# A change to a kernel

A Trainium2 kernel in raw Bass. Each change is traced through the code before it is run; then its result is given, and at the end why.

## The inputs

From the reference program:

~~~python
kernel_name = 'mk_perceiver_d1_seqx_r4_4e488f'
~~~

The reference program's inputs, by name, type and shape:

~~~text
x: float32 [64, 32, 256]
ctx_768: float32 [64, 257, 192]
mask_BxS_bf1: bool [64, 32]
mask_BxS2_bf1: bool [64, 257]
L0_xattn_Wq: float32 [256, 128]
L0_xattn_Wk: float32 [192, 128]
L0_xattn_Wv: float32 [192, 256]
L0_xattn_W_film_in: float32 [256, 512]
L0_xattn_b_film_in: float32 [512]
L0_xattn_W_film_out: float32 [256, 512]
L0_xattn_b_film_out: float32 [512]
L0_xattn_g_norm_in: float32 [256]
L0_xattn_b_norm_in: float32 [256]
L0_xattn_g_norm_out: float32 [256]
L0_xattn_b_norm_out: float32 [256]
L0_xattn_g_ffn: float32 [256]
L0_xattn_b_ffn: float32 [256]
L0_xattn_W1: float32 [256, 1024]
L0_xattn_b1: float32 [1024]
L0_xattn_W2: float32 [1024, 256]
L0_xattn_b2: float32 [256]
L0_xattn_log_dt: float32 [256]
L0_xattn_A_re: float32 [256, 64]
L0_xattn_A_im: float32 [256, 64]
L0_xattn_C_re: float32 [256, 64]
L0_xattn_C_im: float32 [256, 64]
L0_xattn_D_skip: float32 [256]
L0_xattn_mod_gate: float32 []
L0_attn_wq: float32 [256, 256]
L0_attn_wk: float32 [256, 256]
L0_attn_wv: float32 [256, 256]
L0_attn_wo: float32 [256, 256]
L0_ffn_w1: float32 [8, 256, 128]
L0_ffn_b1: float32 [8, 128]
L0_ffn_w2: float32 [8, 128, 256]
L0_ffn_b2: float32 [8, 256]
L0_ffn_centroids: float32 [8, 256]
L0_ffn_w_route: float32 [8, 256]
~~~

## The kernel

This version passes the check below. Parts that the changes do not touch are left out, as marked.

~~~python
from contextlib import ExitStack
import numpy as np
import concourse.bass as bass
from concourse import mybir
from concourse.alu_op_type import AluOpType as ALU
F32 = mybir.dt.float32
I32 = mybir.dt.int32
U8 = mybir.dt.uint8
BF16 = mybir.dt.bfloat16
ACT = mybir.ActivationFunctionType
AXX = mybir.AxisListType.X
ET = mybir.EngineType
NB, T, D = 64, 32, 256
G, DV = 257, 192
H, DH = 4, 32
TOPK, NS = 32, 64
HID, NE = 1024, 8
BT = 128 // T
NF = 3 * T
# ... lines 20 to 31 left out
N_FIRST = 4
class Tile:
    def __init__(self, n):
        self.n, self.p = n, n % 2
    def count(self, per, more):
        v = per * self.n + more
        return v if v > 0 else None
    def half(self, per, more):
        v = per * (self.n // 2) + more
        return v if v > 0 else None
def wait(eng, sem, value):
    if value is not None:
        eng.wait_ge(sem, value)
def build(nc, d, out):
    with ExitStack() as ctx:
        def sb(name, shape, dt=F32):
            return ctx.enter_context(nc.sbuf_tensor(name, shape, dt))
        def pb(name):
            return ctx.enter_context(nc.psum_tensor(name, [128, 512], F32))
        def sem(name):
            return ctx.enter_context(nc.semaphore(name))
        mask_dram = nc.dram_tensor("mask_scratch", [NT, BT * G], BF16, kind="Internal").ap()
        any_dram = nc.dram_tensor("any_scratch", [NB, 1], F32, kind="Internal").ap()
# ... lines 55 to 63 left out
        dft_k = cols[:, 224:320]
        hot = cols[:, 320:383]
# ... lines 66 to 69 left out
        mgate = cols[:, 403:404]
        row64 = cols[:, 404:405]
# ... lines 72 to 74 left out
        film1 = sb("film1", [128, 4 * D])
        film2 = sb("film2", [65, 4 * D])
# ... lines 77 to 86 left out
        dft_y = sb("dft_y", [NF, T])
        kern_f = sb("kern_f", [NF, D])
# ... lines 89 to 92 left out
        ctx_l = [sb(f"ctx_l{i}", [128, DV]) for i in range(2)]
# ... lines 94 to 97 left out
        ang = sb("ang", [128, T, D])
        flat = {"ang": ang[:, :, :].rearrange("p a b -> p (a b)")}
        at = {"ang": 0}
        def over(buf, *shape):
            n = int(np.prod(shape))
            v = flat[buf][:, at[buf]:at[buf] + n]
            at[buf] += n
            assert v.shape[1] == n
            if len(shape) == 1:
                return v
            if len(shape) == 2:
                return v.rearrange("p (a b) -> p a b", a=shape[0])
            return v.rearrange("p (a b c) -> p a b c", a=shape[0], b=shape[1])
        xln = [sb(f"xln{i}", [128, D]) for i in range(3)]
        xhat = [sb(f"xhat{i}", [128, D]) for i in range(3)]
        xT = [sb(f"xT{i}", [128, 2, 128]) for i in range(2)]
# ... lines 114 to 120 left out
        am = sb("am", [128, G])
        qk2 = [sb(f"qk2_{i}", [128, BT // 2, H, T]) for i in range(2)]
        top = sb("top", [128, BT, TOPK])
# ... lines 124 to 127 left out
        wsel = sb("wsel", [128, BT, T])
        amT = sb("amT", [128, 2, 128])
# ... lines 130 to 136 stand in the diff
        xt_b = over("ang", D)
        hn = over("ang", D)
        hT = over("ang", D)
        act1 = over("ang", HID // 128, 128)
        xt2 = over("ang", D)
        u_c = over("ang", D)
# ... lines 143 to 187 left out
        kern_t = sb("kern_t", [128, 2, D])
        one0 = sb("one0", [1, T + 2 * D + 65])
# ... lines 190 to 192 left out
        wff = sb("wff", [128, 2, 4 * D])
        brow = had[0:1, :, :].rearrange("p a b -> p (a b)")
        film_t = sb("film_t", [128, D])
        awqk = e_w1[:, 0, :].rearrange("p (a b) -> p a b", a=2)
        wvT = e_w1[:, 1, 0:2 * DV + 2].rearrange("p (a b) -> p a b", a=2)
# ... lines 198 to 202 left out
        valid = prob[0:NB, 1, :]
        vm = sb("vm", [NB, G], BF16)
        anyv = sb("anyv", [NB, 3])
# ... lines 206 to 209 left out
        BB = ctx.enter_context(nc.psum_tensor("BB", [128, 2, 512], F32))
        PC = ctx.enter_context(nc.psum_tensor("PC", [128, 2, 512], F32))
        B0, B1, PA, C0 = BB[:, 0, :], BB[:, 1, :], PC[:, 0, :], PC[:, 1, :]
        D0, D1 = pb("D0"), pb("D1")
# ... lines 214 to 221 left out
        chains = {n: sem("self_" + n) for n in "tm g0 g1 g2 g3 len top taken u xhat best y gate bn2 bn3 pT".split()}
# ... lines 223 to 225 left out
        ld_xT = [sem("ld_xT0"), sem("ld_xT1")]
        st_out = [sem("st_out0"), sem("st_out1")]
        LD_CENT, LD_K, LD_FILM, LD_ROWS, LD_W, LD_W2, N_CTX, N_CN = 16 * 3, 16 * 2, 16 * 4, 16 * 2, 16 * 5, 16 * 3, 16 * 4, 16 * 2
# ... lines 229 to 235 left out
        N_FILLS = 12
        block = ctx.enter_context(nc.Block())
        @block.sync
        def _(sp):
            def load(dst, src, to):
                sp.dma_start(dst, src).then_inc(s[to], 16)
            def contexts(a):
                at = ld_ctx[a.p]
# ... lines 244 to 248 left out
            def rest(a):
                at = ld_cn[a.p]
                sp.dma_start(ctx_n[a.p][:, :, :, :], d["ctx_n"][a.n]).then_inc(at, 16)
                sp.dma_start(ctx_l[a.p][:, :], d["ctx_l"][a.n]).then_inc(at, 16)
            def tokens(k):
                sp.dma_start(x_all[:, 4 * k:4 * k + 4, :], d["x"][:, 4 * k:4 * k + 4, :]).then_inc(ld_x[k], 16)
            def queries(a):
                wait(sp, s["qT_mm"], a.count(1, -1))
                sp.dma_start(xT[a.p][:, :, :], d["xT"][a.n]).then_inc(ld_xT[a.p], 16)
            def step(a, dd):
                if a:
                    if a.n + 1 < NT:
                        queries(Tile(a.n + 1))
                    wait(sp, s["z_v"], a.count(1, -1))
# ... lines 263 to 265 left out
                if dd:
                    wait(sp, s["fin_g"], dd.count(1, 1))
                    sp.dma_start(out[dd.n], out_sb[dd.p][:, :]).then_inc(st_out[dd.p], 16)
# ... lines 269 to 271 left out
            sp.dma_start(xT[0][:, :, :], d["xT"][0]).then_inc(ld_xT[0], 16)
            tokens(0)
            load(c2[:, :, :], d["c2"], "ld_c")
            sp.wait_ge(s["setup_v"], 1)
            load(mask_dram.rearrange("a (b g) -> (a b) g", b=BT), vm[:, :], "scratch_out")
            contexts(Tile(0))
            load(rep[:, :, :], d["rep"], "ld_cent")
# ... lines 279 to 309 stand in the diff
            sp.wait_ge(s["qkw_mm"], 1)
            load(e_w1[:, :, :], d["e_w1"], "ld_w2")
            sp.wait_ge(s["setup_prod"], 4)
            load(w2, d["W2"], "ld_w2")
            load(e_w2, d["e_w2"], "ld_w2")
            for n in range(1, NT + 3):
                step(Tile(n + 1) if n + 1 < NT else None, Tile(n - 3) if n >= 3 else None)
            for p in range(2):
                sp.wait_ge(st_out[p], 16 * NT // 2)
        @block.gpsimd
        def _(pool):
            ts, tt = nc.gpsimd.tensor_scalar, nc.gpsimd.tensor_tensor
            count = [0]
            def link(ins):
                ins.then_inc(s["chain_g"], 1)
                count[0] += 1
                pool.wait_ge(s["chain_g"], count[0])
# ... lines 327 to 336 left out
            def norm_inputs(t):
                wait(pool, s["xt_v"], t.count(1, -2))
                ts(xln[t.n % 3][:, :], x_all[:, t.n, :], mean_x[:, t.n, 0:1], rs_x[:, 0, t.n:t.n + 1], ALU.subtract, ALU.mult).then_inc(s["xln_g"], 1)
                wait(pool, s["xf_v"], t.count(1, -2))
                ts(xhat[t.n % 3][:, :], x_all[:, t.n, :], mean_x[:, t.n, 0:1], rs_x[:, 1, t.n:t.n + 1], ALU.subtract, ALU.mult).then_inc(chains["xhat"], 1)
# ... lines 342 to 377 left out
            ts(vm[:, :], valid, MASKED, -MASKED, ALU.mult, ALU.add).then_inc(s["setup_v"], 1)
# ... lines 379 to 381 left out
            tt(a_abs[:, 0, :], a_abs[:, 0, :], a_abs[:, 1, :], ALU.add).then_inc(s["a_sq"], 1)
            def roots(first, last):
                n = last - first
                v, y = var_x[:, :, first:last], rs_x[:, :, first:last]
                h, t, m = (b[:, 0:2 * n].rearrange("p (a b) -> p a b", a=2) for b in (nw_h, nw_t, mhalf))
                link(ts(v[:, 0, :], mean_x[:, first:last, 1], EPS, None, ALU.add))
                link(ts(v[:, 1, :], mean_x[:, first:last, 1], 1.0 + EPS, EPS * EPS, ALU.mult, ALU.add))
                ts(h, v, -0.5, None, ALU.mult)
                link(tt(y, v, m, ALU.pow))
                link(tt(t, y, y, ALU.mult))
# ... lines 392 to 397 stand in the diff
            tt(o1, c2[:, :, :], pairs(are), ALU.mult)
            link(tt(o2, c2[:, :, :], pairs(aim), ALU.mult))
# ... lines 400 to 407 stand in the diff
            norm_inputs(Tile(0))
            pool.wait_ge(s["ld_cent"], LD_CENT)
            pool.wait_ge(s["ld_any"], 16)
            link(nc.gpsimd.tensor_copy(text_m[:, :], tm8[:, :]))
            link(ts(text_m[:, :], text_m[:, :], 1.0 / H, None, ALU.mult))
            link(tt(text_m[:, :], text_m[:, :], anyb[:, :], ALU.mult))
# ... lines 414 to 420 stand in the diff
                    ins = tt(f[0:n, 0:D], f[0:n, 0:D], gin[0:n, :], ALU.mult)
                    if n == 128:
                        link(ins)
                ins.then_inc(s["film_g"], 1)
            def centroids():
                pool.wait_ge(s["cent_ss"], 1)
                link(ts(cent_s[:, :], cent_s[:, :], TINY, None, ALU.max))
# ... lines 428 to 434 stand in the diff
                    ins.then_inc(chains[name], 1)
                    k[0] += 1
                    wait(pool, chains[name], tile.count(n, k[0]))
# ... lines 438 to 458 left out
            def result(t):
                wait(pool, s["acc_v"], t.count(NE + 1, NE + 1))
                wait(pool, st_out[t.p], t.half(16, 0))
                nc.gpsimd.tensor_tensor(out_sb[t.p][:, :], acc[0][:, :], acc[1][:, :], ALU.add).then_inc(s["fin_g"], 1)
            def step(a, b, c, dd):
                following = next_tile(a)
                def weights(t, q):
                    wait(pool, chains["tm"], t.count(1, 1))
                    wait(pool, s["rsum_v"], t.count(2, q + 1))
                    wait(pool, s["am_mm"], t.count(1, 0))
                    for k in (2 * q, 2 * q + 1):
# ... lines 470 to 475 stand in the diff
                if dd and dd.n > 0:
                    result(Tile(dd.n - 1))
                if c:
                    wait(pool, s["x1_v"], c.count(1, 0))
# ... lines 480 to 486 stand in the diff
                    roots(a.n + 2, (8, NT)[a.n // 4])
                if b:
                    norm(0, b)
                    wait(pool, s["hT_mm"], b.count(1, 1))
                    nc.gpsimd.tensor_tensor(xt_b[:, :], xt[:, :], b2[:, :], ALU.add).then_inc(s["xtb_g"], 1)
# ... lines 492 to 503 left out
        def _(act):
            A = nc.scalar.activation
            def copy(dst, src, done):
                A(dst, src, ACT.Copy).then_inc(s[done], 1)
# ... lines 508 to 515 left out
            def keyed(a, low=BB, first=D):
                wait(act, s["qk_mm"], a.count(1, 1))
                wait(act, s["sc_mm"], a.count(4, -4))
                for h, banks, shift in ((2, PC, 0), (0, low, first)):
                    if banks is BB:
                        wait(act, s["had_v"], a.count(2, -3))
                    for dst, at, n in ((qk1[a.p], 0, BT), (qk2[a.p], 128, BT // 2)):
                        ins = A(dst[:, :, h:h + 2, :].rearrange("p b h t -> p h b t"),
                                banks[:, :, shift + at:shift + at + T * n].rearrange("p h (b t) -> p h b t", b=n), ACT.Copy)
                    ins.then_inc(s["qk_a"], 1)
            def exps(a, q):
                for k in range(2):
                    wait(act, s["mr1_v"], a.count(4, 2 * q + k + 1))
                    A(expo[:, 2 * q + k, :], S[k][:, 0:G], ACT.Exp, bias=nmax[:, 2 * q + k:2 * q + k + 1], scale=srs[:, a.n, 2 * q + k:2 * q + k + 1]).then_inc(s["exp_a"], 1)
# ... lines 530 to 538 stand in the diff
                    wait(act, s["lg_mm"], one(dd))
                    copy(dots[:, :], D0[:, D:D + 2 * NE], "dots_a")
                if b:
                    wait(act, s["am_mm"], one(b))
                    copy(am[:, :], PA[:, 0:G], "am_a")
                    wait(act, s["amT_mm"], one(b))
                    copy(amT[:, :, :].rearrange("p a b -> p (a b)"), PA[:, 0:256], "amT_a")
# ... lines 546 to 552 stand in the diff
                    A(e_d[:, :], logit[:, :], ACT.Exp, bias=nbest[:, :]).then_inc(s["ed_a"], 1)
                if b:
# ... lines 555 to 560 stand in the diff
                    copy(gateT[0:NE, :], PA[0:NE, 0:128], "gT_a")
                    gelus(act2, 1, D0, e_b1, "e1b_mm", "g2b_a", dd)
                if following:
                    keyed(following)
# ... lines 565 to 572 left out
                if c:
# ... lines 574 to 577 left out
                    A(p_c[:, :], C0[:, D:D + T], ACT.Exp, bias=nmax_c[:, :], accum_out=sum_c[:, :]).then_inc(s["pc_a"], 1)
# ... lines 579 to 582 left out
                if c:
                    wait(act, s["r_mm"], one(c))
                    A(r_c[:, :, :, :].rearrange("p j b t -> p b j t"), C0[:, D:2 * D].rearrange("p (b j t) -> p b j t", b=BT, j=2), ACT.Copy).then_inc(s["r_a"], 1)
# ... lines 586 to 595 left out
            A(a3[:, 2, :], a3[:, 2, :], ACT.Exp).then_inc(s["setup_dt"], 1)
            act.wait_ge(s["setup_ang"], 1)
            A(ang[:, 18, 0:128], s4a[:, 0, :], ACT.Exp).then_inc(s["setup_exp"], 1)
            act.wait_ge(s["setup_red"], 1)
            act.wait_ge(s["fills"], 2)
            A(ang[:, 19, 0:128], ang[:, 17, 0:128], ACT.Sin, bias=half_pi[:, :])
            A(ang[:, 19, 128:256], ang[:, 17, 128:256], ACT.Sin).then_inc(s["setup_sin"], 1)
            first = Tile(0)
            query(first)
            keyed(first, SS, 0)
# ... lines 606 to 624 stand in the diff
        def _(dve):
            V = nc.vector
            n_chain = [0]
            def link(ins):
                ins.then_inc(s["chain_v"], 1)
                n_chain[0] += 1
                dve.wait_ge(s["chain_v"], n_chain[0])
            def tokens(first, last):
# ... lines 633 to 637 left out
                ins.then_inc(s["bnx_done"], 1)
            def root_rows(k, first, last):
                dve.wait_ge(s["rep_mm"], k + 1)
                n = last - first
                rs_rows = D1[:, 0:BT * n].rearrange("p (b n) -> p n b", b=BT)
                V.tensor_scalar(srs[:, first:last, :], rs_rows, SCALE, None, ALU.mult)
                V.tensor_scalar(nsrs[:, first:last, :], rs_rows, -SCALE, None, ALU.mult).then_inc(s["srs_v"], 1)
            TOP_AT = ((0, 2, 4, 8), (6, 10, 12, 14))
            def maxima(a, q):
                for k in range(2):
                    wait(dve, s["sc_mm"], a.count(4, 2 * q + k + 1))
                    V.max(top[:, 2 * q + k, 0:8], S[k][:, 0:G]).then_inc(chains["top"], 1)
                wait(dve, chains["top"], a.count(16, TOP_AT[q][0] + 2))
                V.tensor_tensor(nmax[:, 2 * q:2 * q + 2], top[:, 2 * q:2 * q + 2, 0], nsrs[:, a.n, 2 * q:2 * q + 2], ALU.mult).then_inc(s["nmax_v"], 1)
            def take(a, q):
                for k in range(2):
                    V.match_replace(work[:, 2 * q + k, :], top[:, 2 * q + k, 0:8], S[k][:, 0:G], TAKEN).then_inc(s["mr1_v"], 1)
            def top8(a, q, r8):
                find8(a, q, r8)
                take8(a, q, r8)
            def find8(a, q, r8, ks=(0, 1)):
                for k in ks:
                    if r8 == 1:
                        wait(dve, s["mr1_v"], a.count(4, 2 * q + k + 1))
                    else:
                        wait(dve, chains["taken"], a.count(12, 6 * q + 2 * (r8 - 2) + k + 1))
                    V.max(top[:, 2 * q + k, 8 * r8:8 * r8 + 8], work[:, 2 * q + k, :]).then_inc(chains["top"], 1)
            def take8(a, q, r8, ks=(0, 1)):
                for k in ks:
                    wait(dve, chains["top"], a.count(16, TOP_AT[q][r8] + k + 1))
                    V.match_replace(work[:, 2 * q + k, :], top[:, 2 * q + k, 8 * r8:8 * r8 + 8], work[:, 2 * q + k, :], TAKEN).then_inc(chains["taken"], 1)
            def prob_of(a, q, k):
                wait(dve, s["am_mm"], a.count(1, 0))
                wait(dve, chains["taken"], a.count(12, 6 * q + 4 + k + 1))
                wait(dve, s["exp_a"], a.count(4, 2 * q + k + 1))
                V.scalar_tensor_tensor(prob[:, 2 * q + k, :], work[:, 2 * q + k, :], TAKEN, expo[:, 2 * q + k, :], ALU.is_equal, ALU.mult,
                                       accum_out=psum_row[:, 2 * q + k:2 * q + k + 1]).then_inc(s["prob_v"], 1)
            def sums(a, q):
                wait(dve, s["prob_v"], a.count(4, 2 * q + 2))
                wait(dve, s["wsel_g"], a.count(4, 2 * q - 2))
                V.reciprocal(rsum_row[:, 2 * q:2 * q + 2], psum_row[:, 2 * q:2 * q + 2]).then_inc(s["rsum_v"], 1)
            def probs(a, q):
# ... lines 680 to 685 stand in the diff
                def gated(ks):
                    for k in ks:
                        bank = (D1, D0)[k // 2 % 2][:, k % 2 * D:k % 2 * D + D]
                        wait(dve, s["eo_mm"], dd.count(NE + 1, min(k // 2 * 2 + 2, NE + 1)))
                        if k == 0:
                            wait(dve, s["gate_v"], one(dd))
                            wait(dve, s["fin_g"], dd.count(1, 0))
                            V.scalar_tensor_tensor(acc[0][:, :], bank, gate[:, 0:1], x2[dd.p][:, :], ALU.mult, ALU.add).then_inc(s["acc_v"], 1)
                        elif k == 1:
                            V.tensor_scalar(acc[1][:, :], bank, gate[:, 1:2], None, ALU.mult).then_inc(s["acc_v"], 1)
                        else:
                            wait(dve, s["acc_v"], dd.count(NE + 1, k - 1))
                            if k < NE:
                                V.scalar_tensor_tensor(acc[k % 2][:, :], bank, gate[:, k:k + 1], acc[k % 2][:, :], ALU.mult, ALU.add).then_inc(s["acc_v"], 1)
                            else:
                                V.tensor_tensor(acc[0][:, :], bank, acc[0][:, :], ALU.add).then_inc(s["acc_v"], 1)
# ... lines 702 to 712 stand in the diff
                    V.tensor_tensor(xt2[:, :], xt_b[:, :], B1[:, 0:D], ALU.add).then_inc(s["xt2_v"], 1)
# ... lines 714 to 721 left out
                if c:
                    wait(dve, s["st1_v"], one(c))
                    V.scalar_tensor_tensor(u_c[:, :], xt2[:, :], mv[1][:, 0:1], gout[:, :], ALU.subtract, ALU.mult).then_inc(chains["u"], 1)
                if a:
                    take(a, 0)
                if dd:
                    wait(dve, s["dots_a"], one(dd))
                    wait(dve, s["inorm_g"], one(dd))
                    V.scalar_tensor_tensor(logit[:, :], dots[:, NE:2 * NE], inorm[:, :], dots[:, 0:NE], ALU.mult, ALU.add).then_inc(chains["best"], 1)
                if a:
                    find8(a, 0, 1)
                if dd:
                    wait(dve, chains["best"], dd.count(2, 1))
                    V.max(best[:, :], logit[:, :]).then_inc(chains["best"], 1)
                if a:
                    take8(a, 0, 1)
# ... lines 738 to 746 stand in the diff
                    wait(dve, chains["u"], one(c))
                    V.scalar_tensor_tensor(x1[:, :], u_c[:, :], rstd[1][:, 0:1], xb_c[:, :], ALU.mult, ALU.add).then_inc(s["x1_v"], 1)
                if dd:
                    wait(dve, s["ed_a"], one(dd))
                    V.scalar_tensor_tensor(pg[:, :], logit[:, :], best[:, 1:2], e_d[:, :], ALU.is_ge, ALU.mult, accum_out=sum_d[:, :]).then_inc(chains["gate"], 1)
                if c:
                    wait(dve, s["x1_v"], one(c))
                    V.bn_stats(bn[2][:, :], x1[:, :]).then_inc(chains["bn2"], 1)
                if dd:
                    wait(dve, chains["gate"], dd.count(2, 1))
                    V.reciprocal(rsum_d[:, :], sum_d[:, :]).then_inc(chains["gate"], 1)
                if c:
                    wait(dve, chains["bn2"], one(c))
                    V.bn_aggr(mv[2][:, :], bn[2][:, :]).then_inc(s["st2_v"], 1)
                if dd:
                    wait(dve, chains["gate"], dd.count(2, 2))
                    V.tensor_scalar(gate[:, :], pg[:, :], rsum_d[:, :], None, ALU.mult).then_inc(s["gate_v"], 1)
                if a:
# ... lines 765 to 775 stand in the diff
                if a:
                    take8(a, 0, 2, (0,))
                if b:
                    wait(dve, s["fwd_mm"], one(b))
                    if following:
                        wait(dve, s["qk_mm"], one(following))
                    if b.n == 0:
                        dve.wait_ge(s["kf_sb"], 1)
                    kern_two = kern_f[:, :].rearrange("p (o b) -> p o b", o=1).broadcast_to([NF, 2, D])
                    V.tensor_tensor(had[0:NF, 0:2, :], BB[0:NF, :, 0:D], kern_two, ALU.mult).then_inc(s["had_v"], 1)
                    if following:
                        wait(dve, s["qk_a"], following.count(2, 1))
                    V.tensor_tensor(had[0:NF, 2:4, :], PC[0:NF, :, D:2 * D], kern_two, ALU.mult).then_inc(s["had_v"], 1)
# ... lines 789 to 879 left out
            V.tensor_scalar(turn[:, 0, :], b, 1 / TWO_PI, 0.25, ALU.mult, ALU.add)
            link(V.tensor_scalar(turn[:, 1, :], b, 1 / TWO_PI, None, ALU.mult))
            link(V.tensor_scalar(turn, turn, MAGIC, -MAGIC, ALU.add, ALU.add))
            link(V.scalar_tensor_tensor(red, turn, -PI_HI, wide(b, 2), ALU.mult, ALU.add))
# ... lines 884 to 889 stand in the diff
            dve.wait_ge(s["wqc_mm"], 1)
            V.tensor_tensor(wq, wq, D0[:, 0:128].rearrange("p (o b) -> p o b", o=1).broadcast_to([128, 2, 128]), ALU.subtract).then_inc(s["wqc_v"], 1)
            dve.wait_ge(s["setup_sin"], 1)
            link(V.tensor_tensor(two(19), two(19), wide(ang[:, 18, 0:128], 2), ALU.mult))
            link(V.tensor_copy(expw[:, 1, :], ang[:, 19, :]))
            link(powers(1, 1, 2, 1, 8))
# ... lines 896 to 901 stand in the diff
            link(V.tensor_copy(d1[:, 1, :], expw[:, 1, 128:256]))
            V.tensor_tensor(o1, d1, wide(ca[:, 0, :], 2), ALU.mult)
# ... lines 904 to 924 stand in the diff
                V.tensor_tensor(half(m1, k), half(expw[:, 8:11, :], 0), wide(u0[:, k, :], 3), ALU.mult)
                ins = V.tensor_tensor(half(m2, k), half(expw[:, 8:11, :], 1), wide(u0[:, k, :], 3), ALU.mult)
# ... lines 927 to 942 stand in the diff
            MM, TR = nc.tensor.matmul, nc.tensor.transpose
# ... lines 944 to 947 left out
            def query(a):
                wait(pe, ld_xT[a.p], a.half(16, 16))
# ... lines 950 to 952 left out
            def keyed(a, low=BB, first=D):
# ... lines 954 to 958 left out
                for h, bank in enumerate(banks):
                    rows = slice(DH * h, DH * h + DH)
                    MM(bank[:, 0:128], wk[rows, 0:128], qT[rows, :], start=True, stop=True)
                for u in range(2):
                    for h, bank in enumerate(banks):
                        rows = slice(DH * h, DH * h + DH)
# ... lines 965 to 967 left out
            def scores(a, q):
                wait(pe, s["qk_a"], a.count(2, 2))
                if q == 0:
                    wait(pe, ld_ctx[a.p], a.half(N_CTX, N_CTX))
                else:
                    wait(pe, s["mr1_v"], a.count(4, 2))
                    wait(pe, s["exp_a"], a.count(4, 2))
                for u in range(2):
                    MM(S[u][:, 0:G], qk1[a.p][:, 2 * q + u, :, :].rearrange("p h t -> p (h t)"), ctx_t1[a.p][:, 2 * q + u, :], start=True, stop=False)
            def scores_end(a, q):
                for u in range(2):
                    rows = slice(64 * u, 64 * u + 64)
                    MM(S[u][:, 0:G], qk2[a.p][rows, q, :, :].rearrange("p h t -> p (h t)"), ctx_t2[a.p][rows, q, :], start=False, stop=False)
                for u in range(2):
                    rows = slice(64 * u, 64 * u + 64)
                    MM(S[u][:, 0:G], pick_b[rows, q, :], mask_t[a.p][rows, :], start=False, stop=True).then_inc(s["sc_mm"], 1)
            def step(a, b, c, dd):
                one = lambda t: t.count(1, 1)
                following = next_tile(a)
                def wide(half, bank, w, xs, done, ms=range(4)):
                    for m in ms:
                        at = 128 * (4 * half + m)
# ... lines 990 to 993 left out
                def experts(ks):
                    for k in ks:
                        bank = (D1, D0)[k // 2 % 2][:, k % 2 * D:k % 2 * D + D]
# ... lines 997 to 1005 left out
                        else:
                            MM(bank, act2[:, k, :], e_w2[:, k, :], start=True, stop=True).then_inc(s["eo_mm"], 1)
# ... lines 1008 to 1018 left out
                if a and a.n == 2:
                    pe.wait_ge(s["cent_n"], 1)
                    pe.wait_ge(s["kf_sb"], 1)
# ... lines 1022 to 1024 left out
                if dd:
                    if dd.n == 0:
                        pe.wait_ge(s["route_a"], 1)
                    wait(pe, s["xl3_v"], one(dd))
                    wait(pe, s["acc_v"], dd.count(NE + 1, 0))
# ... lines 1030 to 1044 stand in the diff
                        ins = MM(D0[:, D:D + 2 * NE], xT3[:, 128 * k:128 * k + 128], route[:, k, :], start=k == 0, stop=k == 1)
                    ins.then_inc(s["lg_mm"], 1)
                if b:
                    wait(pe, s["prob_v"], b.count(4, 4))
                    wait(pe, s["wsel_g"], b.count(4, 4))
                    if following:
                        wait(pe, s["qT_a"], one(following))
# ... lines 1052 to 1054 left out
                if dd and dd.n in (0, 4):
                    wait(pe, s["srs_v"], dd.n // 4 + 2)
# ... lines 1057 to 1065 left out
                if b:
# ... lines 1067 to 1071 left out
                    ins.then_inc(s["z_mm"], 1)
# ... lines 1073 to 1075 left out
                if b:
                    wait(pe, s["z_v"], one(b))
                    TR(PA[:, 256:384], z[:, 0:128], ident[:, :])
                    TR(PA[0:64, 384:512], z[:, 128:DV], ident[:, :]).then_inc(s["zT_mm"], 1)
                if dd:
                    wide(1, D0, e_w1, xT3, "e1b_mm", range(2, 4))
                if b:
                    wait(pe, s["zT_a"], one(b))
# ... lines 1084 to 1096 stand in the diff
                    wait(pe, s["xt2_v"], b.count(1, 0))
                    wait(pe, s["zT_a"], one(b))
# ... lines 1099 to 1101 left out
                    for k, bank in enumerate((B0[:, 0:D], B1[:, 0:D], PA[:, D:2 * D], C0[:, D:2 * D])):
                        rows = slice(T * k, T * k + T)
                        ins = MM(bank[0:NF, :], dft_x[rows, :], xf[rows, :], start=True, stop=True)
                    ins.then_inc(s["fwd_mm"], 1)
                if following:
# ... lines 1107 to 1112 stand in the diff
                    experts(range(0, 2))
                if b:
                    wait(pe, s["had_v"], b.count(2, 2))
                    if following:
                        wait(pe, s["qk_a"], following.count(2, 2))
                    if b.n == 0:
                        pe.wait_ge(s["ld_w"], LD_W)
# ... lines 1120 to 1126 left out
                if b:
                    MM(B1[:, :], zT1[:, :], film1[:, 512:1024], start=True, stop=False)
                    MM(B1[:, :], zT2[:, :], film2[:, 512:1024], start=False, stop=True).then_inc(s["y_mm"], 1)
# ... lines 1130 to 1139 left out
                if c:
                    wait(pe, s["v_a"], one(c))
                    for k in range(BT):
                        rows = slice(T * k, T * k + T)
# ... lines 1144 to 1168 left out
                if c:
                    wait(pe, s["r_a"], one(c))
                    for k in range(2):
                        ins = MM(C0[:, 0:D], r_c[:, k, :, :].rearrange("p b t -> p (b t)"), wo_w[:, k, :], start=k == 0, stop=k == 1)
                    ins.then_inc(s["o2_mm"], 1)
                if b:
                    wait(pe, s["hT_a"], one(b))
# ... lines 1176 to 1181 stand in the diff
                for b in range(BT):
                    ins = MM(D1[:, n * b:n * b + n], rep[:, b, :], rs_x[:, 0, first:last], start=True, stop=True)
                ins.then_inc(s["rep_mm"], 1)
            first = Tile(0)
            pe.wait_ge(s["ld_head"], 16)
            pe.wait_ge(s["fills"], 1)
# ... lines 1188 to 1193 left out
            pe.wait_ge(s["fills"], N_FILLS)
            scores(first, 0)
# ... lines 1196 to 1213 stand in the diff
                    ins = MM(C0[:, m * D:m * D + D], awqk[:, k, 128 * m:128 * m + 128], awqk[:, k, D:2 * D], start=k == 0, stop=k == 1)
            ins.then_inc(s["qkw_mm"], 1)
# ... lines 1216 to 1233 stand in the diff
    f = np.float32
    n = 2 * T
    ph = 2 * np.pi * np.outer(np.arange(1, T), np.arange(T)) / n
    C, S = np.cos(ph), -np.sin(ph)
    one, alt, nil = np.ones((1, T)), ((-1.0) ** np.arange(T))[None], np.zeros((1, T))
# ... lines 1239 to 1242 left out
    hot = np.zeros((128, 2 * T - 1), f)
    hot[:, T - 1] = 2.0
    one0 = np.zeros((1, T), f)
    one0[0, 0] = 1.0
    mask = np.kron(eye, np.ones((T, T)))
    return {
# ... lines 1249 to 1254 left out
        "dft_k": np.tile(np.vstack(fk).T, (4, 1)).astype(f),
# ... lines 1256 to 1258 left out
def kernel(**inputs):
# ... lines 1260 to 1273 left out
    row64 = np.zeros(128, np.float32)
    row64[64] = 1.0
# ... lines 1276 to 1309 left out
~~~

## The check

Each version is built for the chip and then run in the instruction-level simulator with its race detector on. The run must end, and the outputs must be finite and agree with the reference within bounds. A version can fail by a data race, a semaphore race, a deadlock, NaN or inf, wrong values, a read of memory that it has not written, or a refusal by the build. The simulator fills memory that was never written with NaN and refuses most reads of bytes that still belong to an earlier tile.

## Change 1, to the kernel above

~~~diff
--- before.py
+++ after.py
@@ -130,7 +130,7 @@
         z = sb("z", [128, DV])
         zT1 = sb("zT1", [128, 128])
         zT2 = sb("zT2", [65, 128])
-        xf = over("ang", D)
+        xf = sb("xf", [128, D])
         had = sb("had", [NF, BT, D])
         yb = over("ang", D)
         xt = over("ang", D)
@@ -279,31 +279,30 @@
             load(tm8[:, :], d["tmaskT"], "ld_cent")
             load(cent[:, :], d["cent"], "ld_cent")
             load(cols[:, :], d["cols"], "ld_k")
+            sp.wait_ge(s["any_v"], 1)
+            load(any_dram, anyv[:, 2:3], "scratch_any")
             load(one0[:, :], d["one0"], "ld_k")
-            load(wvT, d["WvT"], "ld_film")
-            load(wff[:, :, 0:2 * D], d["W_film_in"], "ld_film")
             sp.wait_ge(s["scratch_out"], 16)
             sp.wait_ge(s["fills"], N_FILLS)
             masks(Tile(0))
+            load(wvT, d["WvT"], "ld_film")
+            load(wff[:, :, 0:2 * D], d["W_film_in"], "ld_film")
+            load(brow, d["b_film"], "ld_film")
             load(wff[:, :, 2 * D:4 * D], d["W_film_out"], "ld_film")
-            load(brow, d["b_film"], "ld_film")
             load(awqk, d["awqk"], "ld_rows")
-            sp.wait_ge(s["any_v"], 1)
-            load(any_dram, anyv[:, 2:3], "scratch_any")
             load(rows5[:, :, :], d["rows5"].broadcast_to([128, 5, D]), "ld_rows")
-            sp.dma_start(xT[1][:, :, :], d["xT"][1]).then_inc(ld_xT[1], 16)
-            rest(Tile(0))
             sp.wait_ge(s["scratch_any"], 16)
             load(anyb[:, :], any_dram.rearrange("b o -> o b").broadcast_to([128, NB]), "ld_any")
+            rest(Tile(0))
+            sp.dma_start(xT[1][:, :, :], d["xT"][1]).then_inc(ld_xT[1], 16)
             contexts(Tile(1))
             masks(Tile(1))
             load(w1[:, :, :], d["W1"], "ld_w")
+            load(dft_y[:, :], d["dft_y"], "ld_w")
+            queries(Tile(2))
             rest(Tile(1))
-            load(dft_y[:, :], d["dft_y"], "ld_w")
             load(wvo[:, :, :], d["wvo"], "ld_w")
             load(route[:, :, 0:NE], d["routeT"], "ld_w")
-            queries(Tile(2))
-            sp.wait_ge(s["fills"], N_FILLS)
             load(e_b2[0:NE, :], d["e_b2"], "ld_w")
             for k in range(1, 4):
                 tokens(k)
@@ -392,6 +391,8 @@
                 link(tt(t, t, h, ALU.mult))
                 link(ts(t, t, 1.5, None, ALU.add))
                 tt(y, y, t, ALU.mult).then_inc(s["rsx_done"], 1)
+            pool.wait_ge(s["bnx_done"], 1)
+            roots(0, N_FIRST)
             o1, o2 = (ang[:, k, :].rearrange("p (a b) -> p a b", a=2) for k in (26, 27))
             pool.wait_ge(s["ld_c"], 16)
             pool.wait_ge(s["a_rec"], 1)
@@ -400,8 +401,6 @@
             link(tt(ca[:, 0, :], o1[:, 0, :], o2[:, 1, :], ALU.add))
             link(tt(ca[:, 1, :], o1[:, 1, :], o2[:, 0, :], ALU.subtract))
             tt(ca[:, :, :], ca[:, :, :], pairs(a_abs[:, 0, :]), ALU.mult).then_inc(s["ca"], 1)
-            pool.wait_ge(s["bnx_done"], 1)
-            roots(0, N_FIRST)
             pool.wait_ge(s["w8_v"], 1)
             squared(8, 8, 9, False)
             squared(8, 9, 10, True)
@@ -414,7 +413,6 @@
             def film_inputs():
                 pool.wait_ge(s["film_a"], 1)
                 pool.wait_ge(s["ld_rows"], LD_ROWS)
-                pool.wait_ge(s["setup_prod"], 4)
                 for f, n in ((film1, 128), (film2, 65)):
                     link(tt(film_t[0:n, :], f[0:n, 0:D], bin_[0:n, :], ALU.mult))
                     link(tt(f[0:n, D:2 * D], f[0:n, D:2 * D], film_t[0:n, :], ALU.add))
@@ -428,7 +426,6 @@
                 link(root_wide(cent_s[:, :], cent_r[:, :], nw_h[0:NE, 0:1], nw_t[0:NE, 0:1], NE))
                 link(ts(cent_r[:, :], cent_r[:, :], 1e12, None, ALU.min))
                 ts(cent[:, :], cent[:, :], cent_r[:, :], None, ALU.mult).then_inc(s["cent_n"], 1)
-            film_inputs()
             def links(name, tile, n):
                 k = [0]
                 def link(ins):
@@ -470,6 +467,9 @@
                         nc.gpsimd.tensor_scalar(wsel[:, k, :], sel[:, :], rsum_row[:, k:k + 1], tm_tile[:, k:k + 1], ALU.mult, ALU.mult).then_inc(s["wsel_g"], 1)
                 if b:
                     weights(b, 1)
+                if b and b.n == 0:
+                    film_inputs()
+                    norm_inputs(a)
                 if a:
                     wait(pool, s["wsel_g"], a.count(4, 0))
                     nc.gpsimd.tensor_copy(tm_tile[:, :], text_m[:, a.n * BT:a.n * BT + BT]).then_inc(chains["tm"], 1)
@@ -480,7 +480,7 @@
                     nc.gpsimd.tensor_tensor(xb_c[:, :], x_all[:, c.n, :], bout[:, :], ALU.add).then_inc(s["xb_g"], 1)
                     norm(1, c)
                     norm(2, c)
-                if following:
+                if following and a.n > 0:
                     norm_inputs(following)
                 if a and a.n in (2, 6):
                     wait(pool, s["bnx_done"], a.n)
@@ -530,9 +530,6 @@
             def step(a, b, c, dd):
                 one = lambda t: t.count(1, 1)
                 following = next_tile(a)
-                if a and a.n == 1:
-                    act.wait_ge(s["kf_mm"], 1)
-                    copy(kern_f[:, :], D1[0:NF, 0:D], "kf_sb")
                 if dd:
                     wait(act, s["xT3_mm"], one(dd))
                     copy(xT3[:, :], D0[:, 0:D], "xT3_a")
@@ -546,7 +543,7 @@
                 if a and a.n == 2:
                     act.wait_ge(s["cent_t"], 1)
                     A(route[:, :, NE:2 * NE], D0[:, 0:2 * NE].rearrange("p (a b) -> p a b", a=2), ACT.Copy).then_inc(s["route_a"], 1)
-                if a:
+                if a and a.n > 1:
                     exps(a, 0)
                 if dd:
                     wait(act, s["nbest_v"], one(dd))
@@ -555,6 +552,13 @@
                     wait(act, s["zT_mm"], one(b))
                     A(zT1[:, :], PA[:, 256:384], ACT.Copy)
                     A(zT2[0:64, :], PA[0:64, 384:512], ACT.Copy).then_inc(s["zT_a"], 1)
+                if b and b.n == 0:
+                    act.wait_ge(s["kt_mm"], 1)
+                    A(kern_t[:, 0, :], D0[:, 0:D], ACT.Copy)
+                    copy(kern_t[:, 1, :], D1[:, 0:D], "kt_sb")
+                    exps(a, 0)
+                    act.wait_ge(s["kf_mm"], 1)
+                    copy(kern_f[:, :], D1[0:NF, D:2 * D], "kf_sb")
                 if dd:
                     gelus(act2, 0, D1, e_b1, "e1a_mm", "g2a_a", dd)
                     wait(act, s["gT_mm"], one(dd))
@@ -606,19 +610,16 @@
             exps(first, 0)
             exps(first, 1)
             act.wait_ge(s["ld_k"], LD_K)
-            act.wait_ge(s["film_mm"], 1)
-            A(film1[:, 0:2 * D], B0[:, :], ACT.Copy, scale=mgate)
-            A(film1[:, 2 * D:4 * D], B1[:, :], ACT.Copy, scale=mgate)
-            for k, bank in enumerate((D0, D1)):
-                A(film2[:, 2 * D * k:2 * D * k + D], bank[0:65, 0:D], ACT.Identity, bias=row64[0:65, :], scale=mgate[0:65, :])
-                ins = A(film2[:, 2 * D * k + D:2 * D * k + 2 * D], bank[0:65, D:2 * D], ACT.Copy, scale=mgate[0:65, :])
-            ins.then_inc(s["film_a"], 1)
+            for f, bank, edge in ((0, B0, D0), (1, B1, D1)):
+                at = 2 * D * f
+                act.wait_ge(s["film_mm"], f + 1)
+                A(film1[:, at:at + 2 * D], bank[:, :], ACT.Copy, scale=mgate)
+                A(film2[:, at:at + D], edge[0:65, 0:D], ACT.Identity, bias=row64[0:65, :], scale=mgate[0:65, :])
+                A(film2[:, at + D:at + 2 * D], edge[0:65, D:2 * D], ACT.Copy, scale=mgate[0:65, :]).then_inc(s["film_a"], 1)
             act.wait_ge(s["qkw_mm"], 1)
             A(qk_w[:, :, :].rearrange("p a b -> p (a b)"), C0[:, :], ACT.Copy, scale=0.25).then_inc(s["qkw_sb"], 1)
             query(Tile(1))
             keyed(Tile(1), SS, 0)
-            act.wait_ge(s["kt_mm"], 1)
-            copy(kern_t[:, :, :], BB[:, :, 0:D], "kt_sb")
             query(Tile(2))
             run(step)
         @block.vector
@@ -680,6 +681,14 @@
                 prob_of(a, q, 0)
                 prob_of(a, q, 1)
                 sums(a, q)
+            def context_sum(b):
+                wait(dve, s["z_mm"], b.count(1, 1))
+                V.scalar_tensor_tensor(z[:, :], ctx_l[b.p][:, :], am[:, G - 1:G], PA[:, 0:DV], ALU.mult, ALU.add).then_inc(s["z_v"], 1)
+            def film_sum(b):
+                wait(dve, s["fin_mm"], b.count(1, 1))
+                wait(dve, chains["xhat"], b.count(1, 1))
+                link(V.tensor_tensor(xf[:, :], xhat[b.n % 3][:, :], B0[:, 0:D], ALU.mult))
+                V.tensor_tensor(xf[:, :], xf[:, :], B0[:, D:2 * D], ALU.add).then_inc(s["xf_v"], 1)
             def step(a, b, c, dd):
                 one = lambda t: t.count(1, 1)
                 following = next_tile(a)
@@ -702,11 +711,9 @@
                 if dd:
                     wait(dve, s["rs3_g"], one(dd))
                     V.tensor_scalar(xl3[:, :], x2[dd.p][:, :], mv[3][:, 0:1], rstd[3][:, 0:1], ALU.subtract, ALU.mult).then_inc(s["xl3_v"], 1)
-                if b:
+                if b and b.n > 0:
                     top8(b, 1, 3)
-                    prob_of(b, 1, 0)
-                    prob_of(b, 1, 1)
-                    sums(b, 1)
+                    probs(b, 1)
                 if c:
                     wait(dve, s["h2_mm"], one(c))
                     wait(dve, s["xtb_g"], one(c))
@@ -738,9 +745,8 @@
                 if dd:
                     wait(dve, chains["best"], dd.count(2, 2))
                     V.tensor_scalar(nbest[:, :], best[:, 0:1], -1.0, None, ALU.mult).then_inc(s["nbest_v"], 1)
-                if b:
-                    wait(dve, s["z_mm"], one(b))
-                    V.scalar_tensor_tensor(z[:, :], ctx_l[b.p][:, :], am[:, G - 1:G], PA[:, 0:DV], ALU.mult, ALU.add).then_inc(s["z_v"], 1)
+                if b and b.n > 0:
+                    context_sum(b)
                 if c:
                     wait(dve, s["rs1_g"], one(c))
                     wait(dve, s["xb_g"], one(c))
@@ -765,11 +771,8 @@
                     find8(a, 0, 2)
                 if a and 2 <= a.n < 6:
                     tokens(2 * a.n + 4, 2 * a.n + 6)
-                if b:
-                    wait(dve, s["fin_mm"], one(b))
-                    wait(dve, chains["xhat"], one(b))
-                    link(V.tensor_tensor(xf[:, :], xhat[b.n % 3][:, :], B0[:, 0:D], ALU.mult))
-                    V.tensor_tensor(xf[:, :], xf[:, :], B0[:, D:2 * D], ALU.add).then_inc(s["xf_v"], 1)
+                if b and b.n > 0:
+                    film_sum(b)
                 if c:
                     wait(dve, s["rs2_g"], one(c))
                     V.tensor_scalar(xl2[:, :], x1[:, :], mv[2][:, 0:1], rstd[2][:, 0:1], ALU.subtract, ALU.mult).then_inc(s["xl2_v"], 1)
@@ -884,6 +887,10 @@
             link(V.scalar_tensor_tensor(red, turn, -PI_LO, red, ALU.mult, ALU.add))
             V.tensor_scalar(red[:, 0, :], red[:, 0, :], PI_IN - HALF_PI, -PI_IN - HALF_PI, ALU.min, ALU.max)
             V.tensor_scalar(red[:, 1, :], red[:, 1, :], PI_IN, -PI_IN, ALU.min, ALU.max).then_inc(s["setup_red"], 1)
+            dve.wait_ge(s["setup_v"], 1)
+            link(V.reduce_max(anyv[:, 0:1], valid, AXX))
+            link(V.reciprocal(anyv[:, 1:2], anyv[:, 0:1]))
+            V.tensor_tensor(anyv[:, 2:3], anyv[:, 0:1], anyv[:, 1:2], ALU.mult).then_inc(s["any_v"], 1)
             dve.wait_ge(s["a_sq"], 1)
             V.reciprocal(a_abs[:, 0, :], a_abs[:, 0, :]).then_inc(s["a_rec"], 1)
             tokens(0, N_FIRST)
@@ -896,6 +903,14 @@
             link(powers(2, 1, 3, 2, 8))
             dve.wait_ge(s["fills"], 5)
             powers(4, 1, 5, 4, 8).then_inc(s["w8_v"], 1)
+            root_rows(0, 0, N_FIRST)
+            dve.wait_ge(s["srs_v"], 1)
+            for q in range(2):
+                maxima(first, q)
+                take(first, q)
+                for r8 in (1, 2, 3):
+                    top8(first, q, r8)
+                probs(first, q)
             dve.wait_ge(s["ca"], 1)
             d1, o1, o2, u0 = two(20), two(21), two(22), uu[:, 0, :].rearrange("p (a b) -> p a b", a=2)
             V.tensor_scalar(d1[:, 0, :], expw[:, 1, 0:128], -1.0, None, ALU.add)
@@ -904,21 +919,8 @@
             link(V.tensor_tensor(o2, d1, wide(ca[:, 1, :], 2), ALU.mult))
             V.tensor_tensor(u0[:, 0, :], o1[:, 0, :], o2[:, 1, :], ALU.subtract)
             link(V.scalar_tensor_tensor(u0[:, 1, :], o1[:, 1, :], -1.0, o2[:, 0, :], ALU.mult, ALU.subtract))
-            dve.wait_ge(s["setup_v"], 1)
-            link(V.reduce_max(anyv[:, 0:1], valid, AXX))
-            link(V.reciprocal(anyv[:, 1:2], anyv[:, 0:1]))
-            V.tensor_tensor(anyv[:, 2:3], anyv[:, 0:1], anyv[:, 1:2], ALU.mult).then_inc(s["any_v"], 1)
-            root_rows(0, 0, N_FIRST)
-            dve.wait_ge(s["srs_v"], 1)
-            maxima(first, 0)
-            take(first, 0)
             def products(k):
                 V.tensor_tensor(ang[:, 8 * k:8 * k + 8, :], expw[:, 0:8, :], wide(uu[:, k, :], 8), ALU.mult).then_inc(s["setup_prod"], 1)
-            products(0)
-            top8(first, 0, 1)
-            find8(first, 0, 2)
-            maxima(first, 1)
-            take(first, 1)
             dve.wait_ge(s["pw_g"], 1)
             m1, m2 = (ang[:, k:k + 3, :] for k in (16, 20))
             for k in range(2):
@@ -927,16 +929,13 @@
             link(ins)
             V.tensor_tensor(half(uu[:, 1:4, :], 0), half(m1, 0), half(m2, 1), ALU.add)
             link(V.tensor_tensor(half(uu[:, 1:4, :], 1), half(m1, 1), half(m2, 0), ALU.subtract))
+            context_sum(first)
+            products(0)
+            dve.wait_ge(s["ld_k"], LD_K)
+            dve.wait_ge(s["ld_rows"], LD_ROWS)
+            film_sum(first)
             for k in range(1, 4):
                 products(k)
-            take8(first, 0, 2)
-            find8(first, 0, 3)
-            take8(first, 0, 3)
-            probs(first, 0)
-            top8(first, 1, 1)
-            top8(first, 1, 2)
-            dve.wait_ge(s["ld_k"], LD_K)
-            dve.wait_ge(s["ld_rows"], LD_ROWS)
             run(step)
         @block.tensor
         def _(pe):
@@ -1030,15 +1029,9 @@
                     transposes(D0, xl3, "xT3_mm")
                 if a and a.n in (3, 7):
                     rows_of_roots(a.n // 4 + 1, a.n + 1, (8, NT)[a.n // 4])
-                if a:
+                if a and a.n > 1:
                     scores(a, 0)
                     scores_end(a, 0)
-                if a and a.n == 1:
-                    pe.wait_ge(s["kt_sb"], 1)
-                    for h in range(2):
-                        for k in range(2):
-                            ins = MM(D1[0:NF, 128 * h:128 * h + 128], dft_k, kern_t[:, h, 128 * k:128 * k + 128], start=k == 0, stop=k == 1)
-                    ins.then_inc(s["kf_mm"], 1)
                 if dd:
                     wait(pe, s["xT3_a"], one(dd))
                     for k in range(2):
@@ -1084,13 +1077,12 @@
                     wait(pe, s["gb_a"], b.count(1, 0))
                     if b.n == 0:
                         pe.wait_ge(s["film_g"], 1)
-                        pe.wait_ge(s["kt_sb"], 1)
                     MM(B0[:, :], zT1[:, :], film1[:, 0:512], start=True, stop=False)
                     MM(B0[:, :], zT2[:, :], film2[:, 0:512], start=False, stop=True).then_inc(s["fin_mm"], 1)
                 if dd:
                     wait(pe, s["gate_v"], one(dd))
                     TR(PA[0:NE, 0:128], gate[:, :], ident[:, :]).then_inc(s["gT_mm"], 1)
-                if a:
+                if a and a.n > 1:
                     scores(a, 1)
                 if b:
                     wait(pe, s["xf_v"], one(b))
@@ -1107,6 +1099,9 @@
                     if c:
                         wait(pe, s["x2_v"], c.count(1, 0))
                     keyed(following)
+                if a and a.n == 1:
+                    state_kernel()
+                    scores(a, 1)
                 if a:
                     scores_end(a, 1)
                 if dd:
@@ -1176,6 +1171,31 @@
                     wide(0, B1, w1, hT, "w1a_mm")
                 if b:
                     wide(1, B0, w1, hT, "w1b_mm")
+            def film_rows(bank, f, rows):
+                m = rows.stop - rows.start
+                if m == 65:
+                    MM(bank[0:65, :], one0[:, T + 2 * D:T + 2 * D + 65], brow[:, 512 * f:512 * f + 512], start=True, stop=False)
+                for k in range(2):
+                    ins = MM(bank[0:m, :], wvT[:, k, rows], wff[:, k, f * 512:f * 512 + 512], start=k == 0 and m == 128, stop=k == 1)
+                if m == 65:
+                    ins.then_inc(s["film_mm"], 1)
+            def state_kernel():
+                pe.wait_ge(s["film_a"], 2)
+                for h, bank in enumerate((D0, D1)):
+                    MM(bank[0:T, 0:D], one0[:, 0:T], one0[:, T + D * h:T + D * h + D], start=True, stop=False)
+                for lag in range(T):
+                    if lag % 8 == 0:
+                        pe.wait_ge(s["setup_prod"], lag // 8 + 1)
+                    rows = slice(T * (lag % 4), T * (lag % 4) + T)
+                    for h, bank in enumerate((D0, D1)):
+                        ns = slice(NS * h, NS * h + NS)
+                        ins = MM(bank[rows, 0:D], hot[ns, T - 1 - lag:2 * T - 1 - lag], ang[ns, lag, :], start=0 < lag < 4, stop=lag >= T - 4)
+                ins.then_inc(s["kt_mm"], 1)
+                pe.wait_ge(s["kt_sb"], 1)
+                for h in range(2):
+                    for k in range(2):
+                        ins = MM(D1[0:NF, D + 128 * h:D + 128 * h + 128], dft_k, kern_t[:, h, 128 * k:128 * k + 128], start=k == 0, stop=k == 1)
+                ins.then_inc(s["kf_mm"], 1)
             def rows_of_roots(k, first, last):
                 n = last - first
                 pe.wait_ge(s["rsx_done"], k + 1)
@@ -1196,18 +1216,15 @@
             scores_end(first, 0)
             pe.wait_ge(s["ld_cent"], LD_CENT)
             rows_of_roots(0, 0, N_FIRST)
+            pe.wait_ge(s["ld_film"], LD_FILM)
+            pe.wait_ge(s["ld_k"], LD_K)
+            film_rows(B0, 0, slice(0, 128))
             scores(first, 1)
             scores_end(first, 1)
-            pe.wait_ge(s["ld_film"], LD_FILM)
-            pe.wait_ge(s["ld_k"], LD_K)
+            film_rows(D0, 0, slice(128, DV + 1))
+            film_rows(B1, 1, slice(0, 128))
             pe.wait_ge(s["srs_v"], 1)
-            for f, bank in enumerate((D0, D1)):
-                MM(bank[0:65, :], one0[:, T + 2 * D:T + 2 * D + 65], brow[:, 512 * f:512 * f + 512], start=True, stop=False)
-            for rows, m, (f_in, f_out) in ((slice(0, 128), 128, (B0, B1)), (slice(128, DV + 1), 65, (D0, D1))):
-                for f, bank in enumerate((f_in, f_out)):
-                    for k in range(2):
-                        ins = MM(bank[0:m, :], wvT[:, k, rows], wff[:, k, f * 512:f * 512 + 512], start=k == 0 and m == 128, stop=k == 1)
-            ins.then_inc(s["film_mm"], 1)
+            film_rows(D1, 1, slice(128, DV + 1))
             pe.wait_ge(s["ld_rows"], LD_ROWS)
             for m in range(2):
                 for k in range(2):
@@ -1216,18 +1233,8 @@
             query(Tile(1))
             pe.wait_ge(s["qkw_sb"], 1)
             keyed(Tile(1), SS, 0)
-            pe.wait_ge(s["film_a"], 1)
-            for h, bank in enumerate((B0, B1)):
-                MM(bank[0:T, 0:D], one0[:, 0:T], one0[:, T + D * h:T + D * h + D], start=True, stop=False)
-            for lag in range(T):
-                if lag % 8 == 0:
-                    pe.wait_ge(s["setup_prod"], lag // 8 + 1)
-                rows = slice(T * (lag % 4), T * (lag % 4) + T)
-                for h, bank in enumerate((B0, B1)):
-                    ns = slice(NS * h, NS * h + NS)
-                    ins = MM(bank[rows, 0:D], hot[ns, T - 1 - lag:2 * T - 1 - lag], ang[ns, lag, :], start=0 < lag < 4, stop=lag >= T - 4)
-            ins.then_inc(s["kt_mm"], 1)
-            pe.wait_ge(s["qk_a"], 4)
+            scores(Tile(1), 0)
+            scores_end(Tile(1), 0)
             query(Tile(2))
             run(step)
 def _constants():
~~~

### Trace

1. The hunks, in order.
 - Buffers: `xf` leaves the `ang` overlay and becomes its own [128, 256] fp32 buffer. Later overlays of `ang` (`yb`, `xt`, `xt_b`, ...) move down by D elements.
 - SP: the `any_v` wait and `any_dram` store move up. The `ld_film` loads move behind `masks(Tile(0))`. `rest`, `queries`, `dft_y` and `xT[1]` are reordered, and one `fills` wait goes.
 - Pool: `roots(0, N_FIRST)` moves before the `ca` work. `film_inputs()` moves into the step with `b.n == 0` and loses its `setup_prod` wait. `norm_inputs(a)` is added there, and `norm_inputs(following)` is gated by `a.n > 0`.
 - `exps(a, 0)` for tile 1 moves behind them. The film copies are split by `film_mm` 1 and 2, and `film_a` now reaches 2.
 - DVE: `context_sum` and `film_sum` become helpers. The `anyv` work moves up. The prologue selects tile 0 in one loop over q and r8, before the `u0` work. Tile 0's `context_sum` and `film_sum` run in the prologue.
 - PE: `film_rows` and `state_kernel` become helpers. Film products interleave with scores. `state_kernel` runs in step 1 on D0/D1. Tile 1's `scores(.., 0)` move into the prologue.

2. `xf`. The growth is 1024 bytes per partition, small. Tile 0's `xf` is written by `film_sum(first)` before `products(1..3)` fill `ang[:, 8:32]`; with its own buffer it no longer shares those bytes. `ang` is then read by PE in `state_kernel`. The overlay `xt_b` is written by Pool behind `norm(0, b)`; the `yb` and `xt` writers are left out. No fault is shown here.

3. SP. Does waiting for `any_v` early close a cycle? On DVE, `any_v` needs `setup_v`, from Pool's `ts(vm[:, :], valid, ...)`, and the DVE work that ends in `setup_red`. SP itself waited for `setup_v` earlier. The one load now behind the `any_v` wait that could matter is `one0`, on `ld_k`; the printed DVE lines wait for `ld_k` only after the prologue selection. `valid` is `prob[0:NB, 1, :]`: its DVE read now precedes every write of `prob` in the same queue, and the `link` on it waits for completion. The printed lines give no cycle. DVE lines 789 to 879 are left out.

4. Pool. `roots(0, N_FIRST)` waits `bnx_done` ≥ 1. DVE posts that in `tokens(0, N_FIRST)`, after `a_rec`, which needs `a_sq`, which Pool has already posted. So `rsx_done` arrives, PE runs `rows_of_roots(0, 0, N_FIRST)` after `LD_CENT`, and `rep_mm` reaches 1. DVE's `root_rows(0, 0, N_FIRST)` can proceed and `srs_v` becomes 1. This closes.

5. PE before the second scores. `film_rows(B0, 0, ...)` needs `LD_FILM` = 64 (wvT, two halves of wff, brow: four loads of 16, all before any wait on tile 0's selection) and `LD_K` = 32 (cols, one0). Then `scores(first, 1)` waits `mr1_v` ≥ 2 and `exp_a` ≥ 2. `mr1_v` comes from DVE's `take(first, 0)`, and `exp_a` from ACT's `exps(first, 0)`. Both need only `sc_mm` 1 and 2, plus the DVE products `nmax` and `srs`. `film_rows(D0, ...)` overwrites D0 after DVE's read for `wqc_v`, because the `mr1_v` increments are later in DVE's queue than that read. This closes.

6. DVE prologue counts. The question: do the counts fixed in `TOP_AT = ((0, 2, 4, 8), (6, 10, 12, 14))` fit the new order? That line is not in the diff. `chains["top"]` is incremented by one at each `V.max` in `maxima` and `find8`, on DVE only.
 The old prologue gave: `maxima(first, 0)` → 2; `top8(.., 0, 1)` → 4; `find8(.., 0, 2)` → 6; `maxima(first, 1)` → 8; `find8(first, 0, 3)` → 10. The wait base for q = 0, r8 = 3 is 8, so 9 and 10, which fits. Base 6 for q = 1, r8 = 0 fits too.

7. The new loop by hand, tile n = 0, q = 0. For n = 0, `a.count(16, m)` is m.
 - `maxima(first, 0)`: two `V.max`, top = 2. It waits `TOP_AT[0][0] + 2` = 2, met.
 - `take(first, 0)`: `mr1_v` = 2.
 - r8 = 1: `find8` waits `mr1_v` 1 and 2, and top becomes 4. `take8` waits 2 + 1 = 3 and 2 + 2 = 4, met; `taken` = 2.
 - r8 = 2: `find8` waits `taken` 1 and 2, and top becomes 6. `take8` waits 4 + 1 = 5 and 6, met; `taken` = 4.
 - r8 = 3: `find8` waits `taken` 3 and 4, and top becomes 8. `take8` runs `wait(dve, chains["top"], a.count(16, TOP_AT[q][r8] + k + 1))` with `TOP_AT[0][3]` = 8 and k = 0: it waits for 9.

8. Can anything lift top from 8 to 9? The next increments are in `maxima(first, 1)`, which follow `top8(first, 0, 3)` and `probs(first, 0)` in the same DVE stream. The Trainium skill says the VectorE queue is strict FIFO, and a wait that blocks holds all DVE code behind it. No printed instruction of another engine touches `chains["top"]`. The passing code's waits of 9 and 10 were met exactly by its own V.max count, so no hidden increment precedes them in the old order either. DVE stops for ever with top = 8.

9. The rest stalls behind it. PE can still finish `scores(first, 1)`, since `mr1_v` is 2. `sc_mm` reaches 4, but `mr1_v` stays at 2, so ACT's `exps(first, 1)` waits for 3 and never passes. `film_a` then never rises, `qkw_sb` never comes, and PE blocks at `pe.wait_ge(s["qkw_sb"], 1)`. SP and Pool end in waits too.

10. The remaining places, briefly. `state_kernel` uses D0[:, 0:D] and D1[:, 0:D] after `film_a` ≥ 2, so the film banks are read out first. `kern_f` goes through D1[0:NF, D:2D] while ACT's `kt_sb` read of D1 is already complete (`pe.wait_ge(s["kt_sb"], 1)`). `film_a` is posted twice while `film_inputs` waits only for 1; this would let Pool read `film1[:, D:2D]` after the first post, and that half is written by then. Whether the second half is ordered for its later readers is carried partly by PE's `film_a` ≥ 2. All of this lies beyond the stall.

11. Weighing. The wait for top ≥ 9 at count 8 is certain on every schedule, since one engine both waits and would increment. It comes in the prologue, before the moved step code runs. No data race is shown on the way there. The forecast is a deadlock at DVE's `take8(first, 0, 3)`.

Verdict before the run: it deadlocks (chance of passing: 2 in 100).

### Result

The version deadlocked.

~~~text
DeadlockException: Deadlock detected!
simulate(): machine quiescent with 11 timeline(s) still parked — deadlock:
  Core 0: DVE waits for an instruction of its own.
  Core 0: DVE is stuck at I-2729 (MatchReplace, kernel.py:669): self_top (Sem233) is 8 and must be >= 9. DVE I-2741 (Max, kernel.py:650) would add 1, but comes 7 instructions after this wait, on the same engine; 247 more instructions would add to it.
  Core 0: SP is stuck at I-103 (DMACopy, kernel.py:241): setup_prod (Sem128) is 0 and must be >= 4. DVE I-2801 (TensorTensor, kernel.py:923) would add 1, but comes 44 instructions after I-2729, where DVE is stuck; 3 more instructions would add to it.
  Core 0: ACT is stuck at I-1559 (Activation, kernel.py:529): mr1_v (Sem154) is 2 and must be >= 3. DVE I-2746 (MatchReplace, kernel.py:655) would add 1, but comes 10 instructions after I-2729, where DVE is stuck; 61 more instructions would add to it.
  Core 0: PE is stuck at I-5855 (EventSemaphore, just before kernel.py:960): qkw_sb (Sem138) is 0 and must be >= 1. ACT I-1572 (Act
~~~

## Trying a fix

Steps 6 to 8 already found this: `self_top` is 8 and must be at least 9 at `take8(first, 0, 3)`. Tile 0 now needs bases 6 for q = 0, r8 = 3 and 8 for `maxima(first, 1)`; later tiles keep theirs. The message is cut in PE's entry.

~~~diff
--- before.py
+++ after.py
@@ -645,9 +645,12 @@
                 V.tensor_scalar(nsrs[:, first:last, :], rs_rows, -SCALE, None, ALU.mult).then_inc(s["srs_v"], 1)
             TOP_AT = ((0, 2, 4, 8), (6, 10, 12, 14))
+            FIRST_TOP_AT = ((0, 2, 4, 6), (8, 10, 12, 14))
+            def top_at(a, q, r8):
+                return (TOP_AT if a.n > 0 else FIRST_TOP_AT)[q][r8]
             def maxima(a, q):
                 for k in range(2):
                     wait(dve, s["sc_mm"], a.count(4, 2 * q + k + 1))
                     V.max(top[:, 2 * q + k, 0:8], S[k][:, 0:G]).then_inc(chains["top"], 1)
-                wait(dve, chains["top"], a.count(16, TOP_AT[q][0] + 2))
+                wait(dve, chains["top"], a.count(16, top_at(a, q, 0) + 2))
                 V.tensor_tensor(nmax[:, 2 * q:2 * q + 2], top[:, 2 * q:2 * q + 2, 0], nsrs[:, a.n, 2 * q:2 * q + 2], ALU.mult).then_inc(s["nmax_v"], 1)
             def take(a, q):
@@ -666,5 +669,5 @@
             def take8(a, q, r8, ks=(0, 1)):
                 for k in ks:
-                    wait(dve, chains["top"], a.count(16, TOP_AT[q][r8] + k + 1))
+                    wait(dve, chains["top"], a.count(16, top_at(a, q, r8) + k + 1))
                     V.match_replace(work[:, 2 * q + k, :], top[:, 2 * q + k, 8 * r8:8 * r8 + 8], work[:, 2 * q + k, :], TAKEN).then_inc(chains["taken"], 1)
             def prob_of(a, q, k):
~~~

Tile 0 now waits for 7 and 8 at q = 0, r8 = 3, and for 10 in `maxima(first, 1)`; the latter would otherwise have passed at 8, before its own maxima finished. The total stays 16, so later tiles keep their bases. The `taken` counts already fit. The remaining risk is a fault beyond the stall: the moved `ang` overlays, the banks of `state_kernel`, or a left-out wait. The printed order shows none, which makes a pass more likely than not. Chance of passing: 72 in 100.

The patched version passed the check.

The run confirms that tile 0's bases end the stall and that no later fault showed in the simulator; the patched version was not run on a chip. The patch cures the fault and adds no order beyond what each wait needs, and the change's new order is kept whole. The edit in `maxima` was not run alone, so the run does not prove it; with base 6, `maxima(first, 1)` would have waited for 8, a count already reached.

## Why change 1 failed

The rule: a wait on a semaphore that only its own engine raises can be met only by increments earlier in that engine's stream. It comes from the code and the message; the Trainium skill adds that VectorE's queue is strict FIFO. Before the change, `maxima(first, 1)` ran before `find8(first, 0, 3)`, so `TOP_AT` fitted tile 0 as it fits the later tiles. A chip would hang too, since the unmet wait holds DVE's stream (not run).

The trace in hindsight. Steps 7 and 8 decided it; step 6 found the table. Step 8's inference that the old waits of 9 and 10 exclude a hidden increment does not follow, since a wait for at least a count also passes at a higher one; the message settles the point, with the count at 8 and the next increment named on DVE itself. The message bears out step 9's stalls of ACT and PE. Step 1 is wrong in one detail of ACT's order: tile 1's `exps(a, 0)` comes after the `kern_t` copies but before the `kern_f` copy, not behind both; this has no part in the stall. In step 2, `xf` was the first printed overlay, and `at` starts at 0 with no earlier `over` call printed, so the bytes it shared likely lay in the area of `products(0)`, `ang[:, 0:8, :]`, and not in the `ang[:, 8:32]` that the step names; this rests on left-out lines. Step 10 says of `film1[:, D:2D]` that Pool may read it after one post; this holds, as that half is copied before it. Step 3 is too narrow where it calls `one0` "the one load now behind the `any_v` wait that could matter": `masks(Tile(0))` and the `ld_film` loads now wait behind it too. This closes no cycle in the printed lines, since DVE posts `any_v` before it waits for any score, and the message shows SP well past that wait. Step 3 rested partly on left-out lines and step 10 left one ordering open; in the simulator the patched version ran with neither a cycle nor a race there.

To carry over. When a change reorders instructions that increment a shared chain semaphore, recount every wait threshold on it, tables of fixed bases included, for each order in which the helpers are called: here the prologue's order for tile 0 and the order used for the later tiles.
